# A change to a kernel

A Trainium2 kernel in raw Bass. Each change is traced through the code before it is run; then its result is given, and at the end why.

## The inputs

The reference program's inputs, by name, type and shape:

~~~text
L0_attn_x: float32 [4, 256, 256]
L0_attn_Wq: float32 [256, 256]
L0_attn_bq: float32 [256]
L0_attn_Wk: float32 [256, 256]
L0_attn_bk: float32 [256]
L0_attn_Wv: float32 [256, 256]
L0_attn_bv: float32 [256]
L0_attn_Wo: float32 [256, 256]
L0_attn_bo: float32 [256]
L0_ffn_router_weight: float32 [64, 256]
L0_ffn_gate_up_proj: float32 [64, 256, 192]
L0_ffn_down_proj: float32 [64, 96, 256]
L0_c: float32 [4, 256]
L0_wmod: float32 [256, 1536]
~~~

## The kernel

This version passes the check below. Parts that the changes do not touch are left out, as marked.

~~~python
import concourse.bass as bass
# ... lines 2 to 8 stand in the diff
    B, S, H = x.shape
    P = 128
    TPB = S // P
    HC = H // P
    NH = 16
    D = H // NH
    E, _, GU = gate_up.shape
    I = GU // 2
    K = 8
    CAP = 128
    TOK = B * S
    SLOTS = E * CAP
    ROW = H + 4
# ... lines 22 to 27 stand in the diff
    EARLY = 32
    GRP = 8
    SCALE = 1.0 / float(D) ** 0.5
    EPS = 1e-5
    FAR = -3.0e38
    BIGSLOT = 2 * SLOTS
    slot_rows = nc.dram_tensor("slot_rows", [SLOTS, ROW], FP32, kind="Internal").ap()
    sums = [nc.dram_tensor(f"sum{a}", [ACCROWS, H], FP32, kind="Internal").ap() for a in range(NACC)]
    mod_dram = nc.dram_tensor("mod_rows", [B, 2 * H], FP32, kind="Internal").ap()
    ctx = ExitStack()
    with ctx:
        def sb(name, shape, dt=FP32):
            return ctx.enter_context(nc.sbuf_tensor(name, shape, dt))
        def sem(name):
            return ctx.enter_context(nc.semaphore(name))
        arena = sb("arena", [P, E * EW])
        x_sb = sb("x_sb", [P, B * TPB, H])
        gbB = sb("gbB", [P, B, H])
        rows = sb("rows", [P, TPB, ROW])
        cst = sb("cst", [P, 4 * P + NH + E])
        ident = cst[:, 0:P]
        tok = sb("tok", [P, B * TPB + 1], I32)
        router_sb = sb("router_sb", [P, HC, E])
# ... lines 51 to 57 stand in the diff
                n = 1
                for d in shape:
                    n *= d
                w = n * (2 if dt in (BF16, FP16) else 4) // 4
                v = whole[0:parts, cur[0]:cur[0] + w]
                cur[0] += w
                assert cur[0] <= limit
                v = v if dt == FP32 else v.bitcast(dt)
# ... lines 66 to 69 left out
            return take
        ffn = region(stage, 0, stage.shape[1])
        xe = ffn([NXE, ROW])
        xeT = ffn([2, HC * CAP])
        tanhg = ffn([2, I])
        hid0 = ffn([2, I])
        hid = ffn([2, I])
        hidT = ffn([2, CAP], parts=I)
# ... lines 78 to 83 stand in the diff
        v_aug = scratch([TPB, NH, 32])
        qT = scratch([NH // 2, S], FP16)
        att_sb = scratch([2, 512])
        att_tok = scratch([TPB, H])
        attT = scratch([HC, S])
        rope2 = scratch([2 * H])
        wo_sb = scratch([HC, H])
        gaB = scratch([B, H])
# ... lines 92 to 104 left out
        before = region(arena, EARLY * EW, EARLY * EW + 2 * 4 * SC)
        wmod_sb = before([HC, 6 * H])
        at = EARLY * EW + 2 * 4 * SC + TPB * NH * 32
        before = region(arena, at, at + NH * S // 4)
        bias_p = before([3, P], BF16, parts=4 * H // P)
        at += NH * S // 4
        before = region(arena, at, at + 8 * H)
        bias_f = before([2, P], parts=4 * H // P)
# ... lines 113 to 120 stand in the diff
        rows2 = early([TPB, ROW])
        slot_idx2 = early([TPB, K], U32)
        ident16 = early([P], FP16)
        identb = early([P], BF16)
        maskb = early([P], BF16)
        maskTb = early([P], BF16)
        prefixb = early([P], BF16)
        onesb = sb("onesb", [P, P], BF16)[:, :]
# ... lines 129 to 131 left out
        condT = sb("condT", [P, 4, HC, B])
        modT = sb("modT", [P, 4, B])
        modT2 = sb("modT2", [P, 4, B])
        stats = sb("stats", [P, B * TPB, 6])
        mv1 = sb("mv1", [P, B * TPB, 2])
        neg_mean = sb("neg_mean", [P, B * TPB])
        dump = h2T
        rs1 = sb("rs1", [P, 4, B * TPB])
        mv2 = sb("mv2", [P, TPB, 2])
        rs2 = sb("rs2", [P, 4, TPB])
        rmax = sb("rmax", [P, TPB, NH])
# ... lines 143 to 145 left out
        rden = sb("rden", [P, TPB, NH])
        logit = early([TPB, E])
        logit_rep = early([TPB, E])
        top8 = sb("top8", [P, TPB, K])
        exp8 = sb("exp8", [P, TPB, K])
        sum8 = sb("sum8", [P, TPB])
        sel = early([TPB, E], BF16)
        seen = early([TPB + 1, E], BF16)
        code = early([2, TPB, E])
        code8 = sb("code8", [P, TPB, K])
        slot_idx = sb("slot_idx", [P, TPB, K], U32)
        bank = [ctx.enter_context(nc.psum_tensor(f"bank{i}", [P, 512], FP32)) for i in range(8)]
# ... lines 158 to 171 left out
        s_lw = [sem(f"late_experts_loaded{n}") for n in range(3)]
# ... lines 173 to 227 left out
        p_log = sem("logits_in_bank")
        v_top = sem("top8_ready")
        a_sum = sem("sum8_ready")
        v_sel = sem("picks_ready")
        p_cum = sem("ranks_in_bank")
        v_ones = sem("ones_ready")
        v_rank = sem("ranks_bank_free")
        v_slot = sem("slots_ready")
# ... lines 236 to 241 stand in the diff
        p_xeT = sem("xeT_in_bank")
        a_xeT = sem("xeT_ready")
        p_gu = sem("gate_up_in_bank")
        a_tg = sem("tanh_gate_ready")
        a_w = sem("gate_weight_ready")
        v_hid = sem("hidden_ready")
        p_hidT = sem("hiddenT_in_bank")
        a_hidT = sem("hiddenT_ready")
# ... lines 250 to 259 left out
        sum_ld = [[sem(f"sums_loaded{a}_{b}") for b in range(B)] for a in range(NACC)]
# ... lines 261 to 275 left out
        fold_order = sorted(range(NACC), key=lambda a: max(e for e in range(ADDED) if sum_of(e) == a))
        whole = fold_order[0]
# ... lines 278 to 285 left out
        def own_rows(b):
            return isinstance(b, int) and b == B - 2
        def rows_of(b):
            return rows2 if own_rows(b) else rows
        def slots_of(b):
            return slot_idx2 if own_rows(b) else slot_idx
        def wait_rows_free(eng, b):
            eng.wait_ge(g_free, (1, 2, 1, 3)[b] if isinstance(b, int) else b + 1)
        r2 = rope2.rearrange("p (t h) -> p t h", t=TPB)
        def rope_part(t, n):
            return (rope1[:, t, n * H:(n + 1) * H].rearrange("p (h o d) -> p h o d", h=NH, o=1)
                    .broadcast_to([P, NH, 2, D]))
# ... lines 298 to 300 left out
            def link(ins):
                n[0] += 1
                ins.then_inc(chain, 1)
                eng.wait_ge(chain, n[0])
# ... lines 305 to 309 left out
        def _(sp):
            wm = wmod.rearrange("(k p) n -> p k n", p=P)
            xr = x.rearrange("b (t p) h -> p (b t) h", p=P)
            sp.dma_start(x_sb[:, 0:TPB, :], xr[:, 0:TPB, :]).then_inc(s_x0, 16)
            sp.dma_start(condT[:, 0, :, :], cond).then_inc(s_ct, 16)
            sp.dma_start(wmod_sb[:, :, 0:2 * H], wm[:, :, 0:2 * H]).then_inc(s_m0, 16)
            sp.dma_start(bias_f[:, 0, :], bias).then_inc(s_bias, 16)
            sp.dma_start(cst[:, :], consts).then_inc(s_c, 16)
            sp.dma_start(wqkv_sb, wqkvT.rearrange("(k p) n -> p k n", p=P)).then_inc(s_w, 16)
            sp.dma_start(rope_sb[:, :, :, :], rope.rearrange("(t p) a d -> p t a d", p=P)).then_inc(s_rt, 16)
            sp.dma_start(tok[:, :], token_ids).then_inc(s_rt, 16)
            sp.dma_start(x_sb[:, TPB:, :], xr[:, TPB:, :]).then_inc(s_x, 16)
            sp.wait_ge(g_bias, 1)
            for third in range(3):
                sp.dma_start(bias3[third:third + 1, :].rearrange("c (k n) -> c k n", n=P),
                             bias_p[:, third, :]).then_inc(s_b3, 16)
            sp.dma_start(wmod_sb[:, :, 2 * H:], wm[:, :, 2 * H:]).then_inc(s_m, 16)
            sp.dma_start(wo_sb, woT.rearrange("(k p) n -> p k n", p=P)).then_inc(s_w2, 16)
            sp.dma_start(router_sb[:, :, :], routerT.rearrange("(k p) n -> p k n", p=P)).then_inc(s_w2, 16)
            def load_experts(e0, n, s):
                some = bass.ds(e0, n)
                for k in range(HC):
                    sp.dma_start(expert_w[:, some, k * (GU + 1):k * (GU + 1) + GU],
                                 gate_up[some, k * P:(k + 1) * P, :].rearrange("e p f -> p e f")).then_inc(s, 16)
                sp.dma_start(expert_w[0:I, some, HC * (GU + 1):EW],
                             down[some, :, :].rearrange("e i h -> i e h")).then_inc(s, 16)
            sp.wait_ge(s_zero, 1)
            def fill_slots(n):
                sp.dma_start(slot_rows[n * 1024:(n + 1) * 1024, :].rearrange("(e c) r -> c e r", c=CAP),
                             zero_row[:, None, :].broadcast_to([P, 8, ROW])).then_inc(s_fill, 16)
            for n in range(2):
                fill_slots(n)
            sp.wait_ge(a_mod, 1)
            sp.dma_start(mod_dram.rearrange("b (n p) -> (b n) p", p=P), mod_rows[:, :]).then_inc(s_md, 16)
            sp.wait_ge(s_md, 16)
            sp.dma_start(gaB, mod_dram[None, :, H:2 * H].broadcast_to([P, B, H])).then_inc(s_mb, 16)
            sp.dma_start(gbB[:, :, :], mod_dram[None, :, 0:H].broadcast_to([P, B, H])).then_inc(s_mb, 16)
            for n in range(2, 8):
                fill_slots(n)
            for a in range(NACC):
                sp.dma_start(sums[a].rearrange("(n p) h -> p n h", p=P),
                             zero_row[:, None, 0:H].broadcast_to([P, ACCROWS // P, H])).then_inc(s_fill, 16)
            for e0 in range(0, EARLY, GRP):
                load_experts(e0, GRP, s_ew)
            load_experts(EARLY + ANYTIME, E - EARLY - ANYTIME, s_ew)
# ... lines 355 to 364 stand in the diff
                    sp.wait_ge(v_meta, e - GRP + 1)
# ... lines 366 to 371 stand in the diff
                    load_slots(i, j, False)
            with sp.Fori(1, 6) as i:
                load_eight(i)
            sp.dma_start(token_sb, token_row.broadcast_to([P, TOK])).then_inc(s_tr, 16)
            with sp.Fori(6, E // GRP) as i:
                load_eight(i)
            for a in fold_order:
                sp.wait_ge(added[a], 16 * adds_before(ADDED, a))
                for b in range(B):
                    sp.dma_start(part[:, a, b, :, :],
                                 sums[a][b * S:(b + 1) * S, :].rearrange("(t p) h -> p t h", p=P)
                                 ).then_inc(sum_ld[a][b], 16)
            for b in range(B):
                sp.wait_ge(v_out, b + 1)
                sp.dma_start(out[b].rearrange("(t p) h -> p t h", p=P), x_sb[:, bass.ts(b, TPB), :]).then_inc(s_out, 16)
            sp.wait_ge(s_out, 16 * B)
        @block.gpsimd
        def _(pool):
# ... lines 390 to 399 left out
            nc.gpsimd.tensor_copy(zero_row[:, H + 2:H + 3].bitcast(I32), tok[:, B * TPB:B * TPB + 1]).then_inc(s_zero, 1)
            def fresh_rows(b):
                r = rows_of(b)
                nc.gpsimd.memset(r[:, :, H + 3:H + 4], 0.0)
                return nc.gpsimd.tensor_copy(r[:, :, H + 2:H + 3].bitcast(I32),
                                             tok[:, TPB * b:TPB * (b + 1)].rearrange("p (t o) -> p t o", o=1))
# ... lines 406 to 408 left out
            nc.gpsimd.memset(kz[:, :, :].bitcast(FP32), 0.0)
            pool.wait_ge(s_c, 16)
            nc.gpsimd.tensor_copy(ident16, ident)
# ... lines 412 to 414 left out
            nc.gpsimd.tensor_copy(identb, ident)
# ... lines 416 to 418 left out
            nc.gpsimd.tensor_copy(pickb[:, :, :], cst[:, 4 * P:4 * P + NH, None].broadcast_to([P, NH, P])).then_inc(g_csts, 1)
# ... lines 420 to 476 left out
            def scatter(b):
                src, idx = rows_of(b), slots_of(b)
                wait_rows_free(pool, b)
                pool.wait_ge(a_rows, b + 1)
                if b < B - 2:
                    pool.wait_ge(v_slot, TPB * (b + 1))
                    nc.gpsimd.tensor_copy(sent_idx[:, b, :, :], idx[:, :, :])
                    nc.gpsimd.tensor_copy(sent[:, b, :, :], src[:, :, :]).then_inc(g_sent, 1)
                    pool.wait_ge(g_sent, b + 1)
                    src, idx = sent[:, b, :, :], sent_idx[:, b, :, :]
                for t in range(TPB):
                    if b == B - 1:
                        pool.wait_ge(a_rows, B + t)
                    pool.wait_ge(v_slot, TPB * b + t + 1)
                    for k in range(K):
                        if b < B - 2:
                            beside(b, K * t + k)
                        elif b == B - 2:
# ... lines 495 to 506 stand in the diff
                pool.wait_ge(v_ye, e + 1)
                where = bass.IndirectOffsetOnAxis(ap=meta[:, 2, e:e + 1].bitcast(U32), axis=0)
                if adds_before(e, a):
                    pool.wait_ge(added[a], 16 * adds_before(e, a))
                    pool.indirect_dma_start(sums[a], where, ye_ring[e % RING], None, bounds_check=ACCROWS - 1,
                                            oob_is_err=True, compute_op=ALU.add).then_inc(added[a], 16)
                else:
                    pool.indirect_dma_start(sums[a], where, ye_ring[e % RING], None, bounds_check=ACCROWS - 1,
                                            oob_is_err=True).then_inc(added[a], 16)
# ... lines 516 to 518 left out
        def _(act):
# ... lines 520 to 538 left out
            def softmax(b, it):
                n = 0
                for g in range(4):
                    if g >= 2:
                        act.wait_ge(p_pv, 4 * b + g - 1)
                    for part in range(3):
                        act.wait_ge(p_s2, 12 * b + n + 1)
                        dst = probT[:, g % 2, part * 512:(part + 1) * 512]
                        nc.scalar.activation(dst, bank[4 + n % 3][:, :], ACT.Exp, scale=SCALE).then_inc(a_exp, 1)
# ... lines 548 to 558 left out
            def k_copy(it, t):
                act.wait_ge(p_qkT, 4 * it + 2 * t + 2)
                src = bank16[(0, 3)[t]].rearrange("p (g q) -> p g q", q=P)
                for half in range(2):
                    r = slice(64 * half, 64 * half + 64)
                    nc.scalar.activation(kz[r, half::2, t * P:(t + 1) * P], src[r, :, :], ACT.Copy).then_inc(a_kT, 1)
# ... lines 565 to 577 left out
            def h2_copy(b, ts, n, alt):
                act.wait_ge(p_h2T, n)
                q = slice(ts[0] * P, (ts[-1] + 1) * P)
                for k in range(HC):
                    src = back_bank("h2T", alt)[:, k * S:(k + 1) * S]
                    nc.scalar.activation(h2T[:, k, q], src[:, q], ACT.Identity, bias=modT2[:, k, bass.ds(b, 1)],
                                         scale=modT2[:, HC + k, bass.ds(b, 1)]).then_inc(a_h2T, 1)
            def rows_copy(b, ts, n, alt):
                act.wait_ge(p_rows, n)
                wait_rows_free(act, b)
                src = back_bank("h2T", alt)[:, :].rearrange("p (t h) -> p t h", t=TPB)
                nc.scalar.activation(rows_of(b)[:, tiles(ts), 0:H], src[:, tiles(ts), :], ACT.Copy).then_inc(a_rows, 1)
# ... lines 590 to 597 left out
            def statistics(n0, n1):
# ... lines 599 to 601 left out
                link(nc.scalar.activation(neg_mean[:, n0:n1], mv1[:, n0:n1, 0], ACT.Copy, scale=-1.0 / float(H) ** 0.5))
                for n in range(n0, n1):
                    last = nc.scalar.activation(dump[:, n % TPB, :], x_sb[:, n, :], ACT.Square, scale=1.0 / float(H) ** 0.5,
# ... lines 605 to 659 left out
            def expert_steps(i, j, first, last):
                s = GRP * i + j
                if not last:
                    act.wait_ge(p_xeT, s + 1)
                    if not (first and j < 2):
                        act.wait_ge(p_gu, s - 1)
                    nc.scalar.activation(xeT[:, j % 2, :], bank[j % 2][:, 0:HC * CAP], ACT.Copy).then_inc(a_xeT, 1)
                if not (first and j < 1) and not (last and j > 0):
                    q = (j - 1) % GRP
                    act.wait_ge(p_gu, s)
                    act.wait_ge(v_meta, s)
                    if not (first and j < 3):
                        act.wait_ge(v_hid, s - 2)
                    nc.scalar.activation(tanhg[:, q % 2, :], bank[2 + q % 2][:, 0:I], ACT.Tanh, scale=0.5).then_inc(a_tg, 1)
                    if not first:
                        act.wait_ge(v_ye, s - GRP + (j == 0))
                    nc.scalar.activation(gatew[:, q:q + 1], bank[2 + q % 2][:, GU:GU + 1], ACT.Exp,
                                         bias=meta[:, 0, bass.ds(s - 1, 1)]).then_inc(a_w, 1)
                if not (first and j < 2) and not (last and j > 1):
                    q = (j - 2) % GRP
                    act.wait_ge(p_hidT, s - 1)
                    if not (first and j < 4):
                        act.wait_ge(p_ye, s - 3)
                    nc.scalar.activation(hidT[:, q % 2, :], bank[4 + q % 2][0:I, 0:CAP], ACT.Copy).then_inc(a_hidT, 1)
# ... lines 684 to 706 left out
        def _(pe):
            mm = nc.tensor.matmul
            def keep_warm(n, idle=bank[0]):
                for _ in range(n):
                    mm(idle[:, :], onesb, onesb[:, None, :].broadcast_to([P, 4, P]), start=True, stop=True)
            pe.wait_ge(v_ones, 1)
            keep_warm(10)
            pe.wait_ge(v_silu, 1)
            pe.wait_ge(s_m0, 16)
            for n in range(4):
                for k in range(HC):
                    last = mm(bank[4][:, n * B:(n + 1) * B], wmod_sb[:, k, n * P:(n + 1) * P], condT[:, 3, k, :],
# ... lines 719 to 721 left out
            def mod_columns(n0, n1):
                pe.wait_ge(s_m, 16)
                for n in range(n0, n1):
                    c = (n - 4 + HC) % (4 * HC)
                    for k in range(HC):
                        last = mm(bank[7][:, c * B:(c + 1) * B], wmod_sb[:, k, n * P:(n + 1) * P], condT[:, 3, k, :],
                                  start=k == 0, stop=k == HC - 1)
                last.then_inc(p_mod, 1)
            def mod_transpose():
                pe.wait_ge(v_mod, 1)
                nc.tensor.transpose(bank[7][0:B * 2 * HC, P:2 * P], gates.rearrange("p b n -> p (b n)"),
                                    ident).then_inc(p_modR, 1)
            def front(it):
                if not isinstance(it, int) or it > 0:
                    pe.wait_ge(a_kT, 2 * TPB * it)
                pe.wait_ge(v_xn, it + 1)
                for t in range(TPB):
                    for k in range(HC):
                        last = nc.tensor.transpose(bank[3][:, k * S + t * P:k * S + (t + 1) * P],
                                                   xn[:, t, k * P:(k + 1) * P], ident)
                last.then_inc(p_xnT, 1)
            def qkv(it, t, what=(0, 1)):
                pe.wait_ge(a_h1T, HC * (it + 1))
                for n in what:
                    dst, c0, c1 = ((bank[1 + t][:, :], 0, 2 * H), (bank[3][:, t * H:(t + 1) * H], 2 * H, 3 * H))[n]
                    for k in range(HC):
                        mm(dst, h1T[:, k, t * P:(t + 1) * P], wqkv_sb[:, k, c0:c1], start=k == 0, stop=False)
                    if isinstance(it, int) and it == 0 and t == 0:
                        pe.wait_ge(s_b3, 48)
                    mm(dst, ones3, bias3[:, c0:c1], start=False, stop=True).then_inc((p_qkv, p_v)[n], 1)
            def split_transposes(it, t):
# ... lines 753 to 755 left out
                for src, bk in ((q_split, (1, 2)[t]), (k_split, (0, 3)[t])):
                    flat = src[:, t, :, :, :].rearrange("p h a c -> p (h a c)")
# ... lines 758 to 760 left out
            def scores_for_max(it, n0, n1, b):
                for n in range(n0, n1):
# ... lines 763 to 772 left out
                    mm(view[:, :, w - P:w], identb, maskb[:, None, :].broadcast_to([P, len(heads), P]),
                       start=True, stop=False, skip_group_check=True)
                    for i, h in enumerate(heads):
                        last = mm(view[:, i, :], qT[:, h // 2, qt * P:(qt + 1) * P], kz[:, h, 0:w],
                                  start=False, stop=i == len(heads) - 1, skip_group_check=True)
                    last.then_inc(p_s1, 1)
            def neg_transposes(it):
                pe.wait_ge(v_neg, it + 1)
                if not isinstance(it, int) or it > 0:
# ... lines 782 to 786 left out
            def attend(b):
                pe.wait_ge(a_negT, b + 1)
                n = 0
                def pv(g):
# ... lines 791 to 795 left out
                    for kt in range(TPB):
                        for i, h in enumerate(groups[g]):
                            c = (g % 2) * S
                            src = (probT[:, g % 2, i * S:(i + 1) * S] if kt == 0 else
                                   probT[:, g % 2, 4 * S + i * P:4 * S + (i + 1) * P])
                            last = mm(bank[7][32 * i:32 * i + 32, c + kt * P:c + S], v_aug[:, kt, h, :], src,
                                      start=kt == 0, stop=kt == TPB - 1, skip_group_check=True)
                    last.then_inc(p_pv, 1)
                for g in range(4):
                    for heads, kt in ((groups[g][0:2], 0), (groups[g][2:4], 0), (groups[g], 1)):
# ... lines 806 to 810 left out
                        mm(view[:, :, 0:P], identb, maskTb[:, None, :].broadcast_to([P, len(heads), P]),
                           start=True, stop=False, skip_group_check=True)
                        for i, h in enumerate(heads):
                            mm(view[:, i, :], kz[:, h, kt * P:(kt + 1) * P], qT[:, h // 2, kt * P:S],
                               start=False, stop=False, skip_group_check=True)
                            last = mm(view[:, i, :], pickb[:, h, :], negT[:, kt * P:S],
# ... lines 817 to 822 left out
            def att_transposes(b):
                pe.wait_ge(a_att, 2 * b + 2)
                for t in range(TPB):
                    for g in range(4):
                        last = nc.tensor.transpose(bank[4 + t][:, g * P:(g + 1) * P],
                                                   att_sb[:, g // 2, (g % 2) * S + t * P:(g % 2) * S + (t + 1) * P], ident)
                    last.then_inc(p_attq, 1)
            def out_transposes(b, ts, alt):
                for t in ts:
                    pe.wait_ge(v_att, TPB * b + t + 1)
                    for k in range(HC):
                        last = nc.tensor.transpose(back_bank("attT", alt)[:, k * S + t * P:k * S + (t + 1) * P],
                                                   att_tok[:, t, k * P:(k + 1) * P], ident)
                last.then_inc(p_attT, 1)
            def o_proj(ts, n, alt):
                pe.wait_ge(a_attT, n)
                for t in ts:
                    dst = back_bank("o", alt)[:, t * H:(t + 1) * H]
                    for k in range(HC):
                        mm(dst, attT[:, k, t * P:(t + 1) * P], wo_sb[:, k, :], start=k == 0, stop=False)
                    last = mm(dst, ones3, bias3[:, 3 * H:4 * H], start=False, stop=True)
                last.then_inc(p_o, 1)
            def h2_transposes(b, ts, n, alt):
                for t in ts:
                    pe.wait_ge(a_xn2, TPB * b + t + 1)
                    for k in range(HC):
                        last = nc.tensor.transpose(back_bank("h2T", alt)[:, k * S + t * P:k * S + (t + 1) * P],
                                                   r2[:, t, k * P:(k + 1) * P], ident)
                last.then_inc(p_h2T, 1)
            def rows_transposes(ts, alt):
                for t in ts:
                    for k in range(HC):
                        last = nc.tensor.transpose(back_bank("h2T", alt)[:, t * H + k * P:t * H + (k + 1) * P],
                                                   h2T[:, k, t * P:(t + 1) * P], ident)
                last.then_inc(p_rows, 1)
            def router(ts, n, alt):
                pe.wait_ge(a_h2T, HC * n)
                for t in ts:
                    for k in range(HC):
                        last = mm(back_bank("router", alt)[:, t * E:(t + 1) * E], h2T[:, k, t * P:(t + 1) * P],
                                  router_sb[:, k, :], start=k == 0, stop=k == HC - 1)
                last.then_inc(p_log, 1)
            def ranks(ts, n, alt):
                pe.wait_ge(v_sel, n)
                for t in ts:
                    dst = back_bank("router", alt)[:, 256 + t * E:256 + (t + 1) * E]
                    mm(dst, prefixb, sel[:, t, :], start=True, stop=False)
                    last = mm(dst, onesb, seen[:, t, :], start=False, stop=True)
                last.then_inc(p_cum, 1)
            def one_round(it, more):
# ... lines 873 to 884 left out
                else:
                    keep_warm(6)
# ... lines 887 to 897 left out
                else:
                    keep_warm(4, bank[3])
# ... lines 900 to 903 left out
                else:
                    keep_warm(6, bank[3])
                neg_transposes(it)
            front(0)
            keep_warm(2)
# ... lines 909 to 940 left out
            keep_warm(4, bank[4])
            h2_transposes(B - 1, (0,), B, 0)
            router((0,), B, 0)
            rows_transposes((0,), 0)
            keep_warm(2, bank[3])
            h2_transposes(B - 1, (1,), B + 1, 1)
            ranks((0,), B, 0)
            router((1,), B + 1, 1)
# ... lines 949 to 957 stand in the diff
                s = GRP * i + j
                if not last_:
# ... lines 960 to 967 stand in the diff
                    pe.wait_ge(a_xeT, s)
                    if not (first and j < 3):
                        pe.wait_ge(v_hid, s - 2)
                        pe.wait_ge(a_w, s - 2)
                    for k in range(HC):
                        last = mm(bank[2 + q % 2][:, 0:GU + 1], xeT[:, q % 2, k * CAP:(k + 1) * CAP],
                                  expert_w[:, s - 1, k * (GU + 1):(k + 1) * (GU + 1)], start=k == 0, stop=k == HC - 1)
                    last.then_inc(p_gu, 1)
                if not (first and j < 2) and not (last_ and j > 1):
                    q = (j - 2) % GRP
                    pe.wait_ge(v_hid, s - 1)
                    if not (first and j < 4):
                        pe.wait_ge(a_hidT, s - 3)
                    nc.tensor.transpose(bank[4 + q % 2][0:I, 0:CAP], hid[:, q % 2, :], ident).then_inc(p_hidT, 1)
                if not (first and j < 3):
                    q = (j - 3) % GRP
                    pe.wait_ge(a_hidT, s - 2)
                    if not (first and j < 5):
                        pe.wait_ge(v_ye, s - 4)
                    mm(bank[6 + q % 2][:, 0:H], hidT[:, q % 2, :], expert_w[0:I, s - 3, HC * (GU + 1):EW],
# ... lines 988 to 994 left out
            for n in range(3):
                pe.wait_ge(s_lw[n], 16 * 3)
# ... lines 997 to 1002 left out
            pe.wait_ge(a_xeT, E)
            pe.wait_ge(v_hid, E)
            for b in range(B):
                for t in range(TPB):
                    dst = bank[b][:, t * H:(t + 1) * H]
                    of = b * S + t * P
                    for n in range(NPICK):
                        if (b, t) == (0, 0):
                            pe.wait_ge(v_low, n + 1)
                        for y in (own_high, own_mid, own_low):
                            last = mm(dst, picked[:, n, of:of + P], y[:, n, :], start=n == 0 and y is own_high,
# ... lines 1014 to 1016 left out
        def _(dve):
# ... lines 1018 to 1021 left out
            link(V.scalar_tensor_tensor(condT[:, 2, :, :], condT[:, 1, :, :], 1.0, condT[:, 0, :, :], ALU.add, ALU.mult))
            V.tensor_scalar(condT[:, 3, :, :], condT[:, 2, :, :], 0.5, None, ALU.mult).then_inc(v_silu, 1)
            def statistics(n0, n1):
# ... lines 1025 to 1028 left out
                V.tensor_scalar(rs1[:, 0, n0:n1], mv1[:, n0:n1, 1], EPS, None, ALU.add).then_inc(v_var1, 1)
            def refine(rs):
                link(V.scalar_tensor_tensor(rs[:, 1, :], rs[:, 2, :], -0.5, rs[:, 2, :], ALU.mult, ALU.mult))
                link(V.tensor_tensor(rs[:, 1, :], rs[:, 1, :], rs[:, 0, :], ALU.mult))
                link(V.scalar_tensor_tensor(rs[:, 3, :], rs[:, 1, :], 1.5, rs[:, 2, :], ALU.add, ALU.mult))
# ... lines 1034 to 1037 left out
            def modulation_front():
# ... lines 1039 to 1041 left out
                V.tensor_scalar(modT[:, 2:4, :], modv[:, 2:4, :], 1.0, None, ALU.add).then_inc(v_modT, 1)
            def modulation_columns():
# ... lines 1044 to 1046 left out
                link(V.tensor_scalar(modT2[:, HC:2 * HC, :], cols[:, 3 * HC:4 * HC, :], 1.0, None, ALU.add))
                g = gates
                link(V.tensor_copy(g, bank[7][:, 0:B * 2 * HC].rearrange("p (n b) -> p b n", b=B)))
                link(V.tensor_scalar(mod_t[:, 0, :, :], g, 0.0, 2.0, ALU.is_ge, ALU.mult))
                link(V.tensor_scalar(mod_t[:, 0, :, :], mod_t[:, 0, :, :], 1.0, None, ALU.subtract))
                link(V.scalar_tensor_tensor(mod_t[:, 1, :, :], g, -1.0, g, ALU.mult, ALU.max))
                V.scalar_tensor_tensor(g, mod_t[:, 1, :, :], 0.25, mod_t[:, 0, :, :], ALU.max,
                                       ALU.mult).then_inc(v_mod, 1)
            def normalise(it):
                for t in range(TPB):
                    n = TPB * it + t
                    ins = V.tensor_scalar(xn[:, t, :], x_sb[:, n, :], mv1[:, n, 0:1], rs1[:, 3, bass.ts(n, 1)],
                                          ALU.subtract, ALU.mult)
# ... lines 1060 to 1063 left out
            def rope_tile(it, t):
# ... lines 1065 to 1069 left out
                cos = rope_sb[:, t, 0, None, :].broadcast_to([P, heads, D])
                sin = rope_sb[:, t, 1, :].rearrange("p (i two) -> p i two", two=2)
                link(V.tensor_tensor(rope1[:, t, :].rearrange("p (m d) -> p m d", d=D),
                                     qk.rearrange("p (m d) -> p m d", d=D), cos, ALU.mult))
                for o in range(2):
                    link(V.tensor_tensor(r2[:, :, :, o], pairs[:, :, :, 1 - o],
                                         sin[:, None, :, o].broadcast_to([P, heads, D // 2]), ALU.mult))
                V.tensor_tensor(rope1[:, t, :], rope1[:, t, :], rope2, ALU.add).then_inc(v_rope, 1)
# ... lines 1078 to 1083 left out
            def q_copy(it, t):
                dve.wait_ge(p_qkT, 4 * it + 2 * t + 1)
                src = bank16[(1, 2)[t]].rearrange("p (g q) -> p g q", q=P)
                V.tensor_copy(qT[:, :, t * P:(t + 1) * P], src).then_inc(v_qT, 1)
            def maxima(it, n0, n1):
                for n in range(n0, n1):
# ... lines 1090 to 1093 left out
                    src = bank[4 + n % 3][:, 0:nh * w].rearrange("p (h k) -> p h k", k=w)
                    h0 = par + 8 * half + 2 * i0
                    V.tensor_reduce(rmax[:, qt, h0:h0 + 2 * nh - 1:2], src, AX.X, ALU.max).then_inc(v_max, 1)
            def split_maxima(it):
                dve.wait_ge(v_max, 12 * (it + 1))
                link(V.tensor_scalar(negr[:, :, :], rmax[:, :, :], -1.0, None, ALU.mult))
                link(V.tensor_copy(neg2[:, :, 0, :], negr[:, :, :]))
                V.tensor_tensor(neg2[:, :, 1, :], negr[:, :, :], neg2[:, :, 0, :], ALU.subtract).then_inc(v_neg, 1)
            def attention_out(b):
                for t in range(TPB):
                    dve.wait_ge(p_attq, TPB * b + t + 1)
                    src = bank[4 + t][:, :].rearrange("p (m c) -> p m c", c=32)
                    link(V.reciprocal(rden[:, t, :], src[:, :, D]))
                    dst = att_tok[:, t, :].rearrange("p (m par d) -> p par m d", par=2, d=D)
                    V.tensor_tensor(dst, src[:, :, 0:D].rearrange("p (par m) d -> p par m d", par=2),
                                    rden[:, t, :].rearrange("p (par m o) -> p par m o", par=2, o=1).broadcast_to([P, 2, NH // 2, D]),
                                    ALU.mult).then_inc(v_att, 1)
            def residual(b, ts, n, alt):
# ... lines 1112 to 1115 left out
                link(V.tensor_tensor(r2[:, for_all, :], back_bank("o", alt)[:, :].rearrange("p (t h) -> p t h", t=TPB)[:, for_all, :],
                                     mrow(b, ts), ALU.mult))
                link(V.tensor_tensor(xb, xb, r2[:, for_all, :], ALU.add))
# ... lines 1119 to 1122 left out
                V.tensor_scalar(rs2[:, 0, for_all], mv2[:, for_all, 1], EPS, None, ALU.add).then_inc(v_x2, 1)
            def finish_rstd(ts, n):
# ... lines 1125 to 1127 left out
                V.scalar_tensor_tensor(rs2[:, 1, a], mv2[:, a, 0], -1.0, rs2[:, 3, a], ALU.mult, ALU.mult).then_inc(v_nm, 1)
            def picks(b, ts, n, alt):
# ... lines 1130 to 1133 left out
                if not isinstance(n, int):
# ... lines 1135 to 1141 left out
                if len(ts) == TPB:
                    link(last)
                    last = V.tensor_tensor(seen[:, 1, :], seen[:, 0, :], sel[:, 0, :], ALU.add)
                last.then_inc(v_sel, 1)
                V.tensor_scalar(rows_of(b)[:, a, H:H + 1], top8[:, a, 0:1], -1.0, None, ALU.mult).then_inc(v_top, 1)
                dve.wait_ge(v_sel, n)
                if ts == (0,):
                    link(V.tensor_tensor(seen[:, 1, :], seen[:, 0, :], sel[:, 0, :], ALU.add))
                base = cst[:, None, 4 * P + NH:4 * P + NH + E].broadcast_to([P, len(ts), E])
                link(V.tensor_tensor(code[:, 1, a, :], sel[:, a, :], base, ALU.mult))
            def slots(b, ts, n, alt):
                a = tiles(ts)
                dve.wait_ge(a_sum, TPB * b + ts[-1] + 1)
                link(V.reciprocal(rows_of(b)[:, a, H + 1], sum8[:, a]))
                dve.wait_ge(p_cum, n)
                rank = back_bank("router", alt)[:, 256:256 + TPB * E].rearrange("p (t e) -> p t e", t=TPB)[:, a, :]
                link(V.scalar_tensor_tensor(code[:, 0, a, :], rank, -1.0, code[:, 1, a, :], ALU.mult, ALU.add))
                V.scalar_tensor_tensor(code[:, 0, a, :], rank, float(CAP), code[:, 0, a, :], ALU.is_le, ALU.mult).then_inc(v_rank, 1)
                dve.wait_ge(v_rank, n + 1)
                if len(ts) == TPB:
                    link(V.tensor_tensor(seen[:, 0, :], seen[:, TPB - 1, :], sel[:, TPB - 1, :], ALU.add))
# ... lines 1163 to 1168 stand in the diff
            chain_count = [0]
            plain_link, plain_clear = link, clear
            def link(ins):
                chain_count[0] += 1
                plain_link(ins)
            def clear():
                chain_count[0] = 0
                plain_clear()
            def mrow(b, ts):
                return gaB[:, bass.ts(b, 1), :].broadcast_to([P, len(ts), H])
# ... lines 1179 to 1199 left out
            V.tensor_scalar(rs1[:, 0, 2 * TPB:], mv1[:, 2 * TPB:, 1], EPS, None, ALU.add).then_inc(v_var1, 1)
# ... lines 1201 to 1234 left out
            one_round(B - 1, False)
            clear()
            attention_out(B - 1)
            residual(B - 1, (0,), B, 0)
            finish_rstd((0,), B)
            residual(B - 1, (1,), B + 1, 1)
            finish_rstd((1,), B + 1)
            picks(B - 1, (0,), B, 0)
# ... lines 1243 to 1255 stand in the diff
                    dve.wait_ge(a_w, s)
                    if not (first and j < 3):
                        dve.wait_ge(p_hidT, s - 2)
                    link(V.scalar_tensor_tensor(hid0[:, q % 2, :], tanhg[:, q % 2, :], 1.0, gu[:, 0:I], ALU.add, ALU.mult))
                    V.scalar_tensor_tensor(hid[:, q % 2, :], hid0[:, q % 2, :], 0.5, gu[:, I:GU],
                                           ALU.mult, ALU.mult).then_inc(v_hid, 1)
                if not (first and j < 3) and not own:
                    q = (j - 3) % GRP
# ... lines 1264 to 1268 left out
                    V.tensor_scalar(ye_ring[(s - 3) % RING], bank[6 + q % 2][:, 0:H], gatew[:, q:q + 1],
                                    meta[:, 1, s - 3:s - 2],
                                    ALU.mult, ALU.mult).then_inc(v_ye, 1)
            def pick_tokens(e):
# ... lines 1273 to 1276 left out
                link(V.tensor_copy(token_f[:, n:n + 1], xe[:, j, H + 2:H + 3].bitcast(I32)))
                V.tensor_scalar(picked[:, n, :], token_sb, token_f[:, n:n + 1], None, ALU.is_equal).then_inc(v_pick, 1)
            def gate_of_own(e):
                n, q = e - ADDED, e % GRP
                dve.wait_ge(a_w, e + 1)
                V.tensor_tensor(own_gate[:, n:n + 1], gatew[:, q:q + 1], meta[:, 1, e:e + 1], ALU.mult).then_inc(v_gate, 1)
            def rest_of_high(e):
                n, q = e - ADDED, e % GRP
                dve.wait_ge(a_high, n + 1)
                V.scalar_tensor_tensor(own_ye[:, n, :], bank[6 + q % 2][:, 0:H], own_gate[:, n:n + 1], own_high[:, n, :],
                                       ALU.mult, ALU.subtract).then_inc(v_ye, 1)
# ... lines 1288 to 1291 left out
            def add_sum(b, a):
                dve.wait_ge(sum_ld[a][b], 16)
                return V.tensor_tensor(part[:, whole, b, :, :], part[:, whole, b, :, :], part[:, a, b, :, :], ALU.add)
            def add_late(b):
                dve.wait_ge(p_late, b + 1)
                return V.tensor_tensor(part[:, whole, b, :, :], part[:, whole, b, :, :],
                                       bank[b][:, :].rearrange("p (t h) -> p t h", t=TPB), ALU.add)
            def gated(b):
                s0 = part[:, whole, b, :, :]
                ts = slice(TPB * b, TPB * b + TPB)
                link(V.tensor_tensor(s0, s0, gbB[:, b:b + 1, :].broadcast_to([P, TPB, H]), ALU.mult))
                return V.tensor_tensor(x_sb[:, ts, :], x_sb[:, ts, :], s0, ALU.add)
            for s in range(E + 4):
                if s < E and s % RING == 0:
                    clear()
                if s < E + 3:
                    expert_steps(s)
                if ADDED <= s - 1 < E:
                    gate_of_own(s - 1)
                if ADDED <= s - 3 < E:
                    rest_of_high(s - 3)
                if ADDED <= s - 4 < E:
# ... lines 1314 to 1327 stand in the diff
    import concourse.bacc as bacc
    from concourse.bass_utils import run_bass_kernel_spmd
    a = {n.removeprefix("L0_"): np.asarray(v) for n, v in inputs.items()}
    f32 = np.float32
    B, S, H = a["attn_x"].shape
    D, P, E, CAP = 16, 128, a["ffn_router_weight"].shape[0], 128
    half = D // 2
    inv = (1.0 / np.float32(10000.0) ** (np.arange(half, dtype=f32) / f32(half))).astype(f32)
    ang = np.arange(S, dtype=f32)[:, None] * inv[None, :]
    cos = np.repeat(np.cos(ang), 2, axis=-1)
    sin = np.repeat(np.sin(ang), 2, axis=-1)
    sin[:, 0::2] *= -1
    rope = np.stack([cos, sin], 1).astype(f32)
    r = np.arange(P)
    consts = np.concatenate([
        np.eye(P),
        np.where(r[None, :] <= r[:, None], 0.0, -1e30),
        np.where(r[None, :] >= r[:, None], 0.0, -1e30),
        r[:, None] <= r[None, :],
        (r[:, None] % 16 == np.arange(16)[None, :]) & (r[:, None] < 32),
        np.broadcast_to(2 * E * CAP + 1 - CAP * np.arange(E), (P, E)),
    ], 1).astype(f32)
    token_ids = (r[:, None] + P * np.arange(B * S // P + 1)[None, :]).astype(np.int32)
    arrays = {
        "x": a["attn_x"],
        "wqkvT": np.ascontiguousarray(np.concatenate([a["attn_Wq"], a["attn_Wk"], a["attn_Wv"]], 0).T),
        "bias": np.concatenate([a["attn_bq"], a["attn_bk"], a["attn_bv"], a["attn_bo"]]).reshape(-1, P),
        "woT": np.ascontiguousarray(a["attn_Wo"].T),
        "routerT": np.ascontiguousarray(a["ffn_router_weight"].T),
        "gate_up": a["ffn_gate_up_proj"],
        "down": a["ffn_down_proj"],
        "cond": np.ascontiguousarray(a["c"].T.reshape(H // P, P, B).transpose(1, 0, 2)),
        "wmod": a["wmod"],
        "rope": rope,
# ... lines 1362 to 1367 stand in the diff
            for n, v in arrays.items()]
    args.append(nc.dram_tensor("out_y", (B, S, H), mybir.dt.float32, kind="ExternalOutput").ap())
    adaln_moe_program(nc, *args)
    got = run_bass_kernel_spmd(nc, [{f"in_{n}": v for n, v in arrays.items()}], core_ids=[0])
    return got.results[0]["out_y"]
~~~

## The check

Each version is built for the chip and then run in the instruction-level simulator with its race detector on. The run must end, and the outputs must be finite and agree with the reference within bounds. A version can fail by a data race, a semaphore race, a deadlock, NaN or inf, wrong values, a read of memory that it has not written, or a refusal by the build. The simulator fills memory that was never written with NaN and refuses most reads of bytes that still belong to an earlier tile.

## Change 1, to the kernel above

~~~diff
--- before.py
+++ after.py
@@ -2,7 +2,7 @@
 from concourse import mybir
 from contextlib import ExitStack
 def adaln_moe_program(nc, x, wqkvT, bias, woT, routerT, gate_up, down, cond, wmod,
-                      rope, consts, token_ids, token_row, out):
+                      rope, consts, token_ids, token_row, code_row, out):
     FP32, BF16, FP16 = mybir.dt.float32, mybir.dt.bfloat16, mybir.dt.float16
     I32, U32 = mybir.dt.int32, mybir.dt.uint32
     ACT, ALU, AX = mybir.ActivationFunctionType, mybir.AluOpType, mybir.AxisListType
@@ -22,6 +22,7 @@
     NACC = 3
     RING = 16
     NPICK = 9
+    FIRST = 5
     ADDED = E - NPICK
     ACCROWS = TOK + CAP
     EW = HC * (GU + 1) + H
@@ -51,7 +52,7 @@
         zero_row = sb("zero_row", [P, ROW])
         expert_w = arena[:, :].rearrange("p (e w) -> p e w", w=EW)
         NXE = 8
-        stage = sb("stage", [P, NXE * (ROW + 5) + 2 * HC * CAP + 6 * I + 2 * CAP + 224 + 5 * H])
+        stage = sb("stage", [P, NXE * (ROW + 5) + 2 * HC * CAP + 6 * I + 2 * CAP + 224 + 5 * H + 10])
         def region(whole, at, limit):
             cur = [at]
             def take(shape, dt=FP32, parts=P):
@@ -78,6 +79,7 @@
         gatew = ffn([NXE])
         meta = ffn([4, E])
         ye_more = ffn([5, H])
+        first_token = ffn([2, FIRST])
         SC = TPB * S - P
         scratch = region(arena, EARLY * EW, E * EW)
         probT = scratch([2, 4 * SC])
@@ -113,8 +115,13 @@
         early = region(stage, 0, stage.shape[1])
         rope_sb = sb("rope_sb", [P, TPB, 2, D])
         kz = sb("kz", [P, NH, S], FP16)
-        ye_ring = [kz[:, 2 * n:2 * n + 2, :].bitcast(FP32).rearrange("p a d -> p (a d)") for n in range(8)]
-        ye_ring += [ye_more[:, n, :] for n in range(5)]
+        kz_part = [kz[:, 2 * n:2 * n + 2, :].bitcast(FP32).rearrange("p a d -> p (a d)") for n in range(8)]
+        ye_ring = [ye_more[:, n, :] for n in range(5)] + kz_part[4:8] + kz_part[0:4]
+        ones_at = kz[:, 0:8, :].bitcast(FP32).rearrange("p a d -> p (a d)")
+        own_slots = ones_at[:, 0:FIRST * CAP].rearrange("p (e c) -> p e c", c=CAP)
+        own_meta = ones_at[:, FIRST * CAP:FIRST * CAP + 3]
+        code_table = (kz[:, 8:16, :].bitcast(FP32).rearrange("p a d -> p (a d)")[:, 0:FIRST * CAP]
+                      .rearrange("p (e c) -> p e c", c=CAP))
         ye_ring += [rows[:, t, 0:H] for t in range(TPB)] + [zero_row[:, 0:H]]
         sent = early([2, TPB, ROW])
         sent_idx = early([2, TPB, K], U32)
@@ -236,6 +243,9 @@
         g_sent = sem("rows_moved")
         g_free = sem("rows_free")
         g_scat = sem("rows_scattered")
+        g_last = sem("last_rows_scattered")
+        s_cr = sem("code_row_loaded")
+        v_own = sem("own_slots_ready")
         g_rcol = sem("router_columns")
         xe_ld = [sem(f"slot_rows_loaded{j}") for j in range(NXE)]
         v_meta = sem("meta_copied")
@@ -355,10 +365,11 @@
             sp.wait_ge(p_qkT, 4 * B)
             load_experts(EARLY + AFTER_QK, ANYTIME - AFTER_QK, s_lw[0])
             sp.wait_ge(p_pv, 4 * B)
+            sp.dma_start(code_table, code_row.rearrange("o (e c) -> o e c", c=CAP).broadcast_to([P, FIRST, CAP])).then_inc(s_cr, 16)
             load_experts(EARLY, AFTER_PV, s_lw[1])
             sp.wait_ge(v_slot, B * TPB)
             load_experts(EARLY + AFTER_PV, AFTER_QK - AFTER_PV, s_lw[2])
-            sp.wait_ge(g_scat, 16 * K * B * TPB)
+            sp.wait_ge(g_scat, 16 * K * (B * TPB - 1))
             def load_slots(i, j, first):
                 e = GRP * i + j
                 if not first:
@@ -366,6 +377,8 @@
                     sp.wait_ge(p_xeT, e - GRP + 1)
                 sp.dma_start(xe[:, j, :], slot_rows.rearrange("(e c) r -> c e r", c=CAP)[:, e, :]).then_inc(xe_ld[j], 16)
             for j in range(GRP):
+                if j == FIRST:
+                    sp.wait_ge(g_last, 16 * K)
                 load_slots(0, j, True)
             def load_eight(i):
                 for j in range(GRP):
@@ -495,12 +508,14 @@
                             beside_last_attention(K * t + k)
                         pool.indirect_dma_start(
                             slot_rows, bass.IndirectOffsetOnAxis(ap=idx[:, t, k:k + 1], axis=0),
-                            src[:, t, :], None, bounds_check=SLOTS - 1, oob_is_err=False).then_inc(g_scat, 16)
+                            src[:, t, :], None, bounds_check=SLOTS - 1,
+                            oob_is_err=False).then_inc(g_last if (b, t) == (B - 1, TPB - 1) else g_scat, 16)
                         if b < B - 2 and (t, k) == (0, 0):
                             fresh_rows((1, B - 1)[b]).then_inc(g_free, 1)
             for b in range(B):
                 scatter(b)
-            pool.wait_ge(g_scat, 16 * K * B * TPB)
+            for n in range(3):
+                pool.wait_ge(s_lw[n], 16 * 3)
             router_columns(EARLY, E)
             def add_expert(e):
                 a = sum_of(e)
@@ -949,9 +964,10 @@
             rows_transposes((1,), 1)
             ranks((1,), B + 1, 1)
             pe.wait_ge(v_slot, TPB * B)
-            keep_warm(60, bank[4])
-            pe.wait_ge(g_scat, 16 * K * B * TPB)
+            keep_warm(30, bank[4])
+            pe.wait_ge(g_scat, 16 * K * (B * TPB - 1))
             keep_warm(3, bank[4])
+            pe.wait_ge(v_own, 1)
             pe.wait_ge(g_rcol, HC)
             pe.wait_ge(s_ew, 16 * 3 * (EARLY // GRP + 1))
             def expert_steps(i, j, first, last_):
@@ -960,8 +976,17 @@
                     pe.wait_ge(xe_ld[j], 16 * i + 16)
                     if not (first and j < 2):
                         pe.wait_ge(a_xeT, s - 1)
+                    if first and 2 <= j < FIRST + 2:
+                        pe.wait_ge(v_meta, s - 1)
                     for k in range(HC):
-                        last = nc.tensor.transpose(bank[j % 2][:, k * CAP:(k + 1) * CAP], xe[:, j, k * P:(k + 1) * P], ident)
+                        dst = bank[j % 2][:, k * CAP:(k + 1) * CAP]
+                        if first and j < FIRST:
+                            mm(dst, xe[:, j, k * P:(k + 1) * P], ident, start=True, stop=False)
+                            mm(dst, rows[:, TPB - 1, k * P:(k + 1) * P], own_slots[:, j, :], start=False, stop=True)
+                        else:
+                            last = nc.tensor.transpose(dst, xe[:, j, k * P:(k + 1) * P], ident)
+                    if first and j < FIRST:
+                        last = mm(bank[j % 2][:, HC * CAP:HC * CAP + 3], own_slots[:, j, :], own_meta, start=True, stop=True)
                     last.then_inc(p_xeT, 1)
                 if not (first and j < 1) and not (last_ and j > 0):
                     q = (j - 1) % GRP
@@ -1163,6 +1188,9 @@
                 for t in ts:
                     link(V.max(code8[:, t, :], code[:, 0, t, :]))
                 for t in ts:
+                    if isinstance(b, int) and (b, t) == (B - 1, TPB - 1):
+                        link(V.scalar_tensor_tensor(code8[:, t, :], code8[:, t, :], float(2 * SLOTS - FIRST * CAP), code8[:, t, :],
+                                                    ALU.is_le, ALU.mult))
                     V.tensor_scalar(slots_of(b)[:, t, :], code8[:, t, :], -1.0, float(BIGSLOT), ALU.mult, ALU.add).then_inc(v_slot, 1)
             def n_chain():
                 return chain_count[0]
@@ -1243,13 +1271,28 @@
             slots(B - 1, (0,), B, 0)
             picks(B - 1, (1,), B + 1, 1)
             slots(B - 1, (1,), B + 1, 1)
+            dve.wait_ge(s_cr, 16)
+            t = TPB - 1
+            V.tensor_tensor(own_slots, code_table, code[:, 0, t, 0:FIRST, None].broadcast_to([P, FIRST, CAP]), ALU.is_equal)
+            V.tensor_copy(own_meta[:, 0:2], rows[:, t, H:H + 2])
+            V.tensor_scalar(own_meta[:, 2:3], tok[:, B * TPB - 1:B * TPB], 1.0, None, ALU.add).then_inc(v_own, 1)
             def expert_steps(s):
                 j, first, last_ = s % GRP, s < GRP, s >= E
                 own = s - 3 >= ADDED
                 if not last_:
                     dve.wait_ge(xe_ld[j], 16 * (s // GRP) + 16)
-                    V.tensor_copy(meta[:, 0:3, s:s + 1],
-                                  xe[:, j, H:H + 3].rearrange("p (c o) -> p c o", o=1)).then_inc(v_meta, 1)
+                    if s < FIRST:
+                        dve.wait_ge(p_xeT, s + 1)
+                        got = bank[j % 2][:, HC * CAP:HC * CAP + 3]
+                        was, now = first_token[:, 0, s:s + 1], first_token[:, 1, s:s + 1]
+                        V.tensor_tensor(meta[:, 0:2, s], xe[:, j, H:H + 2], got[:, 0:2], ALU.add)
+                        link(V.tensor_scalar(was, xe[:, j, H + 2:H + 3].bitcast(I32), 1.0, None, ALU.add))
+                        link(V.scalar_tensor_tensor(now, got[:, 2:3], 0.0, was, ALU.is_equal, ALU.mult))
+                        link(V.tensor_tensor(now, now, got[:, 2:3], ALU.add))
+                        V.tensor_scalar(meta[:, 2, s:s + 1].bitcast(I32), now, -1.0, None, ALU.add).then_inc(v_meta, 1)
+                    else:
+                        V.tensor_copy(meta[:, 0:3, s:s + 1],
+                                      xe[:, j, H:H + 3].rearrange("p (c o) -> p c o", o=1)).then_inc(v_meta, 1)
                 if not (first and j < 1) and not (last_ and j > 0):
                     q = (j - 1) % GRP
                     gu = bank[2 + q % 2]
@@ -1314,14 +1357,17 @@
                     rest_of_mid(s - 4)
                 if ADDED <= s + 5 < E:
                     pick_tokens(s + 5)
+            for b in range(B):
+                dve.wait_ge(sum_ld[whole][b], 16)
+                if b < 2:
+                    link(add_late(b))
             for a in fold_order[1:-1]:
                 for b in range(B):
-                    if a == fold_order[1]:
-                        dve.wait_ge(sum_ld[whole][b], 16)
                     link(add_sum(b, a))
             for b in range(B):
                 link(add_sum(b, fold_order[-1]))
-                link(add_late(b))
+                if b >= 2:
+                    link(add_late(b))
                 gated(b).then_inc(v_out, 1)
 def kernel(**inputs):
     import numpy as np
@@ -1362,6 +1408,7 @@
         "consts": consts,
         "token_ids": token_ids,
         "token_row": np.arange(B * S).astype(np.float16)[None, :],
+        "code_row": (2 * E * CAP - np.arange(5 * CAP)).astype(f32)[None, :],
     }
     nc = bacc.Bacc("TRN2", target_bir_lowering=False, num_devices=1)
     args = [nc.dram_tensor(f"in_{n}", v.shape, mybir.dt.from_np(v.dtype), kind="ExternalInput").ap()
~~~

### Trace

1. Hunks, in order.
 - Signature and FIRST=5: new DRAM input `code_row`.
 - `stage` grows by 10 words; `first_token = ffn([2, FIRST])`.
 - `ye_ring` is reordered; `own_slots`, `own_meta`, `code_table` are laid in `kz`.
 - Semaphores `g_last`, `s_cr`, `v_own` are added.
 - SP: a `code_table` load after `p_pv`; the `g_scat` target drops by one tile; `g_last` gates j=5.
 - Pool: the last tile increments `g_last`; the `g_scat` wait becomes `s_lw` waits.
 - PE: 30 warmers, lower `g_scat`, `v_own`; experts 0-4 build xeT by matmul, plus 3 metadata columns.
 - DVE: filter on `code8`; own-slot preparation; metadata merge for s<5; reordered final adds.
 - Host: `code_row` array.

2. Sizes. fill_slots covers 8*1024 rows with CAP=128, so E=64, SLOTS=8192, BIGSLOT=16384. Taking H=256, S=256, B=4: HC=2, TPB=2. `stage`: 8*5+224 = 264 covers gatew 8 + meta 256; the added 10 equals 2*5 for `first_token`. The region assert holds exactly. Growth is 40 bytes per partition.

3. `kz` layout. `kz[:, 0:8, :]` is 4096 bytes, 1024 words. own_slots takes words 0-639, own_meta 640-642 (kz_part 0-2). code_table takes 640 words of the upper half (kz_part 4-6). The ring holds 5+4+4+2+1 = 16 = RING entries. No overlap among the new names.

4. Is `kz` free when code_table lands? `sp.wait_ge(p_pv, 4 * B)` precedes the DMA, and the last pv follows every score matmul on PE, whose matmuls the Trainium skill's TensorE page says start and complete in program order. DVE then waits `s_cr` 16, so own_slots comes later still.

5. Do ring writes destroy these bytes early? DVE writes ring 5 (kz_part4) at s=8, long after its code_table read. Ring 9 (kz_part0) is written at s=12. PE's last own_slots read is expert 4, and DVE waited `p_xeT >= 5` at s=4. Ring 14 is `rows[:, 1]`, written at s=17; the scatter reading it ended before `xe_ld[5]`, because SP waited `g_last` 128 first and DVE waits xe_ld[5] at s=5.

6. Codes. Selected code = 16385 - 128e - rank = 16384 - slot. code_row is 16384 - n for n 0..639. Equality against `code[:, 0, t, 0:FIRST]` gives at most one hot column per token in each expert's block. The filter keeps code <= 16384-640 = 15744, i.e. slot >= 640; slot 639 has code 15745 and becomes 0, then slot 16384, out of bounds and dropped with `oob_is_err=False`. No row is lost or doubled. All values are exact in fp32.

7. Does the last scatter race with loads of experts 0-4? Those loads read rows 0-639; the last tile writes only rows >= 640. Earlier scatters total 16*8*7 = 896, exactly the new wait, and `g_scat` receives no other increments. Experts 5-7 wait `g_last` 128, and later loads follow on the same SP stream.

8. xe overlays `early`. xe is words 0-2079. Counting printed early tiles from `sent`: 1040+32+520+16+5*64 = 1928, logit to 2056, logit_rep 2184, sel 2248, seen 2344, code from at least 2344. Is `code` overwritten by xe while own_slots reads it? No: it lies above. xeT (2080-2591) can overlap it, but ACT writes xeT after `p_xeT`, which follows `pe.wait_ge(v_own, 1)`, which follows the DVE read. The rest under xe (sent, rows2, prefixb) had its last use before `v_slot` 8 or `g_scat` 896.

9. PE arithmetic. The first matmul gives xe transposed; the second adds `rows^T @ own_slots`, an [h, slot] sum. Expert slots without scattered rows hold zeros in 0:H. The third writes [slot, 3] at columns 256-258 in the 512-column bank. `start=True` clears bits over the bank, not data, by the skill's PSUM page, and each earlier group has closed, so nothing is lost. `last` is the third matmul, one increment.

10. Who orders PE's read of `rows[:, 1, 0:H]` after ACT's rows_copy? Formerly full `g_scat` implied `a_rows` B+1. Now v_own follows `a_sum` 8, an ACT increment. The order of rows_copy and that Exp on ACT is in left-out lines. rows_transposes((1,)) is issued just after router((1,)), while the Exp needs DVE's top8; a copy placed first closes this. It stays a residual risk, for bank 0/1 reuse as well.

11. Bank reuse: PE at j=2 waits a_xeT 1 and `v_meta` 1; at j=6 `v_meta` 5. Both readers of the bank's previous contents are therefore covered.

12. ACT reads columns 0-255 and DVE columns 256-258 of one bank after the same `p_xeT`. Nothing orders these two reads. The PSUM page says even reads by two engines on one bank and quadrant collide on silicon. The bytes are disjoint and both accesses are reads, so no byte-level race exists; whether the simulator's detector counts read against read by bank is not shown. This is a real risk.

13. Metadata. Token+1 makes zero mean absent: now = (got==0)*was + got, minus 1. Empty slot gives its dummy token; own gives 896+p. `meta[0:2]` sums the row's pair with got; the zero_row H and H+1 values are set in left-out lines. Each DVE op has at most one PSUM input, and was/now are linked.

14. Deadlock? DVE s=0 waits p_xeT 1, needing v_own, issued earlier by DVE. DVE s=1 needs a_w 1 from PE's gu(0), which sits in PE step 1, before PE step 3's v_meta 2. PE step 2 needs v_meta 1, met at DVE s=0. Steps 3-4 repeat this; no cycle. Pool's `s_lw` waits depend on SP loads that need only p_qkT, p_pv and v_slot.

15. Pool's removed wait: router_columns(EARLY, E) writes the late arena; `s_lw[2]` is issued after v_slot 8, when PE and DVE have left the scratch. add_expert then follows v_ye.

16. Tail: `sum_ld[whole][b]` is waited for all b before any add; add_late(0) and (1) wait p_late 1 and 2, and b>=2 run later once each. Each term is added once.

17. Weighing: no certain fault. The riskiest new access is the pair of bank reads in step 12, then the rows read in step 10. For reuse of that bank, `pe.wait_ge(v_meta, s - 1)` closes the write side. The forecast is a pass, with a data race as the main alternative.

Verdict before the run: it passes the check (chance of passing: 66 in 100).

### Result

The version failed with a data race.

~~~text
PsumBankConflict: PSUM bank conflict (core 0): Activation READ(bank0) and the earlier DVE READ(bank0) both use PSUM bank 0, partitions 0-31, and nothing orders them: the earlier instruction is DVE instruction #301 and engine Activation is only synchronized with DVE instructions through #300.
Prior Instruction I-4326 : DVE TensorTensor wait:S[xeT_in_bank]>=1 out=[dt.float32@stage_set+3432:[[4978, 128], [64, 2]]] in=[dt.float32@stage_set+256:[[4978, 128], [1, 2]], dt.float32@bank0_set+256:[[512, 128], [1, 2]]] op=AluOpType.add 
Current Instruction I-1293 : ACT Activation wait:S[xeT_in_bank]>=1 out=[dt.float32@stage_set+2080:[[4978, 128], [1, 256]]] in=[dt.float32@bank0_set:[[512, 128], [1, 256]], 0, 1, 0] func=ActivationFunctionType.Copy  update:S[xeT_ready]++1
  Fil
~~~

## Trying a fix

Step 12 of the trace names this pair. The DVE TensorTensor #301 is the `meta[:, 0:2, s]` add of expert 0, reading `got` at bank0+256. The Activation Copy I-1293 is the xeT copy of columns 0-255. Both wait only for `xeT_in_bank` >= 1. The printed message is cut at "Fil". One repair is to order one read after the other.

~~~diff
--- before.py
+++ after.py
@@ -1284,4 +1284,5 @@
                     if s < FIRST:
                         dve.wait_ge(p_xeT, s + 1)
+                        dve.wait_ge(a_xeT, s + 1)
                         got = bank[j % 2][:, HC * CAP:HC * CAP + 3]
                         was, now = first_token[:, 0, s:s + 1], first_token[:, 1, s:s + 1]
~~~

DVE now reads bank j % 2 only after ACT's copy of that expert. PE's `v_meta` wait orders each later use of the bank for experts 2 to 6. No cycle appears: ACT's copy at step s needs `p_gu` s-1 and earlier results that DVE has already released. Later `a_xeT` increments follow the counted ones on ACT. The remaining risk is a later fault in expert steps or tail that the stop at expert 0 hid. Chance of passing: 84 in 100.

The patched version passed the check.

The pass confirms that ordering the two reads removes the conflict and that the added wait closes no cycle; the patched version was not run on a chip. The patch cures the fault. It gives up the overlap of DVE's metadata merge with ACT's copy for experts 0 to 4. The kept `p_xeT` wait is now implied by `a_xeT`. ACT waiting for `v_meta` s + 1 before its copy would be another place to mend.

## Why change 1 failed

By the Trainium skill's PSUM page, two engines may not access one bank and quadrant at once, reads against reads and disjoint columns included. Before the change DVE took the metadata from `xe` in SBUF, so ACT alone read this bank here. A chip would be at risk too: overlapping ScalarE and VectorE reads raise `PSUM_COLLISION` and mostly return wrong data. Whether these two overlap there was not run.

The trace in hindsight. Step 12 found the pair and called it a real risk, but discounted it with "no byte-level race exists; whether the simulator's detector counts read against read by bank is not shown". The page it cited already settles the matter for the chip. Step 17's "no certain fault" rests on that discount.

The printed code shows the discipline. For the gate bank, DVE issues `dve.wait_ge(a_w, s)` before using `gu`, so ACT's reads of `bank[2 + q % 2]` are finished first. The new `got` read had no such wait.

Step 11's count is right, but it covers only PE against the readers, not one reader against the other. Step 10's residual worry did not fail: the patched version keeps those lines and passes.

Step 16 is wrong that `sum_ld[whole][b]` is waited for all b before any add. The loop waits for b = 0 and issues `add_late(0)` before it waits for b = 1. This is harmless, because each add touches only its own b, whose load has been waited for.

To carry over. When a change makes a second engine read a PSUM bank in a 32-partition quadrant that another engine also reads after the same producer's semaphore, check for a wait between the two readers, even if both only read and their columns are disjoint.
